# A change to a kernel

A Trainium2 kernel in raw Bass. Each change is traced through the code before it is run; then its result is given, and at the end why.

## The inputs

From the reference program:

~~~python
kernel_name = 'mk_xattn_ffn_d2_seqx_r8_9555c8'
~~~

The reference program's inputs, by name, type and shape:

~~~text
x: float32 [16, 128, 128]
ctx_1024: float32 [16, 77, 128]
L0_ffn_Wq: float32 [4, 128, 128]
L0_ffn_bq: float32 [4, 128]
L0_ffn_Wk: float32 [4, 128, 128]
L0_ffn_bk: float32 [4, 128]
L0_ffn_Wv: float32 [4, 128, 128]
L0_ffn_bv: float32 [4, 128]
L0_ffn_Wg1: float32 [128, 128]
L0_ffn_bg1: float32 [128]
L0_ffn_Wg2: float32 [128, 4]
L0_ffn_bg2: float32 [4]
L0_ffn_Wo: float32 [128, 128]
L0_ffn_bo: float32 [128]
L1_xattn_Wq: float32 [128, 128]
L1_xattn_Wk: float32 [128, 128]
L1_xattn_Wv: float32 [128, 128]
L1_xattn_Wo: float32 [128, 128]
L1_ffn_Wq: float32 [16, 128, 8]
L1_ffn_Wk: float32 [16, 128, 8]
L1_ffn_Wv: float32 [16, 128, 8]
L1_ffn_gate_W: float32 [128, 8]
L1_ffn_W1: float32 [8, 128, 512]
L1_ffn_b1: float32 [8, 512]
L1_ffn_W2: float32 [8, 512, 128]
L1_ffn_b2: float32 [8, 128]
L1_ffn_ln1_g: float32 [128]
L1_ffn_ln1_b: float32 [128]
L1_ffn_ln2_g: float32 [128]
L1_ffn_ln2_b: float32 [128]
~~~

## The kernel

This version passes the check below. Parts that the changes do not touch are left out, as marked.

~~~python
from contextlib import ExitStack
import numpy as np
import concourse.bass as bass
from concourse import mybir
F32 = mybir.dt.float32
F16 = mybir.dt.float16
ALU = mybir.AluOpType
ACT = mybir.ActivationFunctionType
X_AXIS = mybir.AxisListType.X
B, T, D, NKC = 16, 128, 128, 77
NH, HD = 16, 8
E0, E1, FF = 4, 8, 512
GROUP = 4
NS = 2
LANES = 2 * NS
SPS = GROUP // NS
W = SPS * T
NG = B // GROUP
CH = FF // 128
UNITS = E1 * CH
NQ = 4
NT = NH // NQ
VW = HD + 1
EPS = 1e-5
KEYS = {"B": T, "C": NKC, "D": T}
SCALE = {"B": HD ** -0.5, "C": HD ** -0.5, "D": D ** -0.5}
MASKED = -60000.0
PACK = (("ident", 128), ("w0", E0 * 3 * D), ("wg1", D), ("wo0", D), ("wq", D), ("wqp", D), ("wk", D), ("wkp", D),
        ("wv", D), ("wo1", D), ("dq", D), ("dk", D), ("dv", D), ("wg2", E0), ("gate", E1), ("bg1", 1),
        ("b0", 3 * E0), ("b1", UNITS), ("cos", T), ("sin", T), ("triL0", SPS * E0 * E0), ("triU0", SPS * E0 * E0),
        ("triL1", SPS * E1 * E1), ("triU1", SPS * E1 * E1))
PACK_AT, PACK_W = {}, 0
for _n, _w in PACK:
    PACK_AT[_n] = (PACK_W, PACK_W + _w)
    PACK_W += _w
ROWS = (("g1", D), ("b1", D), ("g2", D), ("b2", D), ("bg2", E0))
ROWS_AT, ROWS_W = {}, 0
for _n, _w in ROWS:
    ROWS_AT[_n] = (ROWS_W, ROWS_W + _w)
    ROWS_W += _w
HALF = (("ident16", 128), ("maskS", NT * T), ("maskST", NT * T), ("ones", NT * W), ("zeros", NT * W))
HALF_AT, HALF_W = {}, 0
for _n, _w in HALF:
    HALF_AT[_n] = (HALF_W, HALF_W + _w)
    HALF_W += _w
HOPS = (("ctxT", "A.xT", "A.s", "A.pT", "A.o", "B.xT", "B.hid", "B.lg", "B.qk", "B.v", "B.mt", "C.k", "C.v",
         "B.pv", "B.oT", "B.wo"),
        ("C.xT", "C.q", "C.mt", "C.pv", "C.oT", "C.wo",
         "D.xT", "D.qk", "D.v", "D.mt", "D.pv", "D.yT", "D.lg", "D.cT"))
NORMS = (("A", "B"), ("C", "D", "D2"))
LAYERS = (("B",), ("C", "D"))
UPP = SPS * NQ
LOW_DVE = (1, 3, 5)
BANKS, RING = 2, 4
STACK_DMAS = 3 * NT + 1
MAX_DMAS = NT
def way(half):
    def hop(t, name):
        return t, ("hop", name)
    def units(kind, t, L):
        return [(t + n * PITCH, (kind, L, n)) for n in range(UPP)]
    def exps(t, L):
        return (units("E", t, L) + units("PV", t + LAG, L)
                + [(t + PITCH * (n + 1) + 0.6, ("low", L, n)) for n in range(UPP)])
    def norm(t, n):
        return [(t, ("ln1", n)), (t + 2, ("ln2", n))]
    if half == 0:
        return ([(-4, ("load",)), hop(0, "ctxT")] + norm(0, "A")
                + [hop(3, "A.xT"), hop(4.5, "A.s"), hop(7, "A.pT"), hop(8.5, "A.o")] + norm(10, "B")
                + [hop(13, "B.xT"), hop(14.5, "B.hid"), hop(16, "B.lg"), hop(23, "B.qk"), (25, ("stack", "B")),
                   hop(26, "B.v")] + units("M", 37, "B") + [hop(46, "B.mt"), hop(48, "C.k"), hop(50, "C.v")]
                + exps(53, "B") + [hop(66, "B.pv"), hop(67.5, "B.oT"), hop(69, "B.wo")])
    return (norm(0, "C") + [hop(3, "C.xT"), hop(4.5, "C.q"), (8, ("stack", "C"))] + units("M", 19, "C")
            + [hop(28, "C.mt")] + exps(34, "C") + [hop(47, "C.pv"), hop(48.5, "C.oT"), hop(50, "C.wo")]
            + norm(51.5, "D") + [hop(54.5, "D.xT"), hop(56, "D.qk"), (58, ("stack", "D")), hop(59, "D.v")]
            + units("M", 70, "D") + [hop(79, "D.mt")] + exps(85, "D") + [hop(98, "D.pv")] + norm(99.5, "D2")
            + [(102.5, ("y",)), hop(104, "D.yT"), hop(105.5, "D.lg"), hop(109, "D.cT")])
def schedule():
    due = []
    for lane in range(LANES):
        for t, st in way(lane // NS):
            t += START[lane]
            due.append((t % PERIOD, lane // NS + int(t // PERIOD), (st[0], lane) + st[1:]))
    t = MOE_START
    due.append((t, 2, ("moe_start",)))
    for n in range(UNITS):
        due.append((t + (MOE_END - t) * (n + 0.5) / UNITS, 2, ("moe", n)))
    due.append((MOE_END, 2, ("moe_end",)))
    due.sort(key=lambda d: d[0])
    return [d[1:] for d in due]
PERIOD = 115.0
START = (7.0, 19.0, 0.0, 12.0)
PITCH = 1.0
LAG = 3.5
MOE_START, MOE_END = 8.5, 102.0
STEPS = schedule()
def numbers():
    counts = {"bank": 0, "E": 0, "low dve": 0, "low pool": 0}
    table = [{} for _ in range(NG)]
    for it in range(NG + 2):
        before = dict(counts)
        for age, st in STEPS:
            if 0 <= it - age < NG and st[0] in ("M", "E", "low"):
                kinds = {"M": ("bank",), "E": ("bank", "E"),
                         "low": ("low dve" if st[-1] in LOW_DVE else "low pool",)}[st[0]]
                for kind in kinds:
                    table[it - age][(kind,) + st] = counts[kind]
                    counts[kind] += 1
        if it == 2:
            per = {kind: counts[kind] - before[kind] for kind in counts}
    return table, per
NUMBERS, PER_ITERATION = numbers()
N_CONST = 7
LINKS = 102
def build(nc, x, ctx, pack, rows, half, w1, w2, b2, bo, out):
    with ExitStack() as stack:
        def sb(name, shape, dt=F32):
            return stack.enter_context(nc.sbuf_tensor(name, shape, dt))
        def sem(name):
            return stack.enter_context(nc.semaphore(name))
        def per_lane(make, name, *a):
            return [make(f"{name}{s}", *a) for s in range(LANES)]
        def first(make, name, *a):
            return [make(f"{name}{s}", *a) for s in range(NS)] + [None] * NS
        def second(make, name, *a):
            return [None] * NS + [make(f"{name}{s}", *a) for s in range(NS, LANES)]
# ... lines 127 to 136 left out
        neghalf = sb("neghalf", [128, GROUP])
        def P(name, rows_=128):
            a, b = PACK_AT[name]
            return pk[0:rows_, a:b]
        def R(name):
            a, b = ROWS_AT[name]
            return rw[:, a:b]
        def H(name):
            a, b = HALF_AT[name]
            return hf[:, a:b]
# ... lines 147 to 163 left out
        hid = first(sb, "hid", [128, SPS])
        hidw = first(sb, "hidw", [128, SPS, 128])
        lg = per_lane(sb, "lg", [128, SPS * E1])
# ... lines 167 to 182 left out
        hl = per_lane(sb, "hl", [128, 4, W], F16)
        hlC = first(sb, "hlC", [128, 4, W], F16)
        qk = per_lane(sb, "qk", [128, 2, NT, W], F16)
# ... lines 186 to 194 left out
        oT = per_lane(sb, "oT", [128, W])
# ... lines 196 to 202 left out
        yT = second(sb, "yT", [128, W])
        combT = second(sb, "combT", [E1, W])
        ring = RING * NT * T
        def in_ring(view):
            return view.rearrange("p (r w) -> p r w", r=RING)
# ... lines 208 to 223 left out
        bk = [stack.enter_context(nc.psum_tensor(f"bk{i}", [128, NT * T], F32)) for i in range(BANKS)]
        mb = [stack.enter_context(nc.psum_tensor(f"mb{i}", [128, 512], F32)) for i in range(LANES)]
        ub = stack.enter_context(nc.psum_tensor("ub", [128, GROUP * T], F32))
        db = stack.enter_context(nc.psum_tensor("db", [128, GROUP * D], F32))
        s_const = sem("s_const")
        s_w1hi, s_w1lo = sem("s_w1hi"), sem("s_w1lo")
        s_init_dve, s_init_pool = sem("s_init_dve"), sem("s_init_pool")
        s_ones = sem("s_ones")
        s_loaded = first(sem, "s_loaded")
        s_hop = per_lane(sem, "s_hop")
        s_read = per_lane(sem, "s_read")
        s_ve = per_lane(sem, "s_ve")
        s_rstd = per_lane(sem, "s_rstd")
        s_xn = per_lane(sem, "s_xn")
        s_nmA = first(sem, "s_nmA")
        s_hidw = first(sem, "s_hidw")
        s_lsub = per_lane(sem, "s_lsub")
        s_lexp = per_lane(sem, "s_lexp")
        s_wc = first(sem, "s_wc")
        s_qkf = first(sem, "s_qkf")
        s_hi = per_lane(sem, "s_hi")
        s_hl = per_lane(sem, "s_hl")
        s_stack = per_lane(sem, "s_stack")
        s_vhi = per_lane(sem, "s_vhi")
        s_m8 = per_lane(sem, "s_m8")
        s_max = per_lane(sem, "s_max")
        s_on = per_lane(sem, "s_on")
        s_xnb = second(sem, "s_xnb")
        s_y = second(sem, "s_y")
        s_base = second(sem, "s_base")
        s_comb = second(sem, "s_comb")
        s_full = [sem(f"s_full{i}") for i in range(BANKS)]
        s_free = [sem(f"s_free{i}") for i in range(BANKS)]
# ... lines 257 to 265 left out
        c_pool, c_poolF = sem("c_pool"), sem("c_poolF")
        def after(eng, s, value):
            if not (isinstance(value, int) and value <= 0):
                eng.wait_ge(s, value)
        def turn(lists, g, name):
            items = next(l for l in lists if name in l)
            return g * len(items) + items.index(name) + 1
        def hop(g, name):
            return turn(HOPS, g, name)
        def read(g, name):
            return hop(g, name) + 1
        def layer(g, L):
            return turn(LAYERS, g, L)
        def norm(g, N):
            return turn(NORMS, g, N)
        def values(s, L):
            return (vhiC[s % NS], vloC[s % NS]) if L == "C" else (vhi[s], vlo[s])
        def value_heads(t):
            return t[:, :, :, 0:HD].rearrange("p i h e -> p (i h) e")
        def bank_heads(bank, L):
            return bank[0:KEYS[L], 0:W].rearrange("p (n e) -> p n e", e=HD)
        def exp_unit(count, s, L, u):
            unit = ("E", s, L, u)
            return count("E", unit, RING)[0], count("E", unit)[1]
        def low_part(eng, count, st, done):
            _, s, L, u = st
            p, n = exp_unit(count, s, L, u)
            eng.wait_ge(s_exp, n + 1)
            nk = KEYS[L]
            eng.tensor_tensor(plo[0:nk, p, :], probs[0:nk, p, :], phi[0:nk, p, :], ALU.subtract
                              ).then_inc(done, 1)
        def run(eng, step, begin=None):
            def once(it):
                if begin:
                    begin(it)
                for age, st in STEPS:
                    if isinstance(it, int) and not 0 <= it - age < NG:
                        continue
                    def count(kind, unit, ring=1):
                        if isinstance(it, int):
                            n = NUMBERS[it - age][(kind,) + unit]
                            return n % ring, n // ring
                        n, per = NUMBERS[2 - age][(kind,) + unit], PER_ITERATION[kind]
                        assert NUMBERS[3 - age][(kind,) + unit] == n + per and per % ring == 0
                        return n % ring, it * (per // ring) + (n // ring - 2 * (per // ring))
                    step(it - age if age else it, count, st)
            for it in (0, 1):
                once(it)
            with eng.Fori(2, NG) as it:
                once(it)
            for it in (NG, NG + 1):
                once(it)
        block = stack.enter_context(nc.Block())
        @block.sync
        def _(sp):
            for dst, src in ((pk, pack), (hf, half), (w1f, w1), (w2f, w2), (b2f, b2), (bof, bo)):
                sp.dma_start(dst[:], src).then_inc(s_const, 16)
            sp.dma_start(rw[:], rows.partition_broadcast(128)).then_inc(s_const, 16)
            sp.wait_ge(s_const, N_CONST * 16)
            for s in range(LANES):
                sp.dma_start(qk[s][3:128:4, 1, :, :], H("ones")[0:32].rearrange("p (t w) -> p t w", t=NT)
                             ).then_inc(s_ones, 16)
            def step(g, count, st):
                kind = st[0]
                if kind == "load":
                    s = st[1]
                    after(sp, s_read[s], read(g - 1, "A.o"))
                    sp.sem_inc(s_passed[1], 1)
                    b0 = g * GROUP + s * SPS
                    sp.dma_start(xin[s][:], x[bass.ds(b0, SPS)].rearrange("b t d -> t b d")
                                 ).then_inc(s_loaded[s], 16)
                    sp.dma_start(cin[s][:], ctx[bass.ds(b0, SPS)].rearrange("b t d -> t b d")
                                 ).then_inc(s_loaded[s], 16)
                elif kind == "stack":
                    _, s, L = st
                    sp.wait_ge(s_hl[s], layer(g, L))
                    src = hlC[s - NS] if L == "C" else hl[s]
                    for t in range(NT):
                        rows_ = slice(32 * t, 32 * t + 32)
                        for r, pick in enumerate((src[rows_, 0:4:2, :], src[rows_, 0:4:3, :], src[rows_, 1:3, :])):
                            sp.dma_start(qk[s][r:128:4, :, t, :], pick).then_inc(s_stack[s], 16)
                    sp.dma_start(qk[s][3:128:4, 0, :, :], H("zeros")[0:32].rearrange("p (t w) -> p t w", t=NT)
                                 ).then_inc(s_stack[s], 16)
                elif kind == "hop" and st[2].endswith("mt"):
                    _, s, h = st
                    sp.wait_ge(s_read[s], read(g, h))
                    for t in range(NT):
                        sp.dma_start(qk[s][3:128:4, 0, t, :], mT[s][32 * t:32 * t + 32, :]
                                     ).then_inc(s_max[s], 16)
                elif kind == "moe_end":
                    sp.wait_ge(s_outb, g + 2)
                    sp.sem_inc(s_passed[1], 1)
                    sp.dma_start(out[bass.ds(g * GROUP, GROUP)].rearrange("b t d -> t b d"), outb[:]
                                 ).then_inc(s_store, 16)
            run(sp, step)
            sp.wait_ge(s_store, 1 + 16 * NG)
        @block.tensor
        def _(pe):
            mm = pe.matmul
            ident, ident16 = P("ident"), H("ident16")
            def hop_step(g, s, h):
                bank = mb[s]
                pe.wait_ge(s_read[s], hop(g, h))
                if h == "ctxT":
                    pe.wait_ge(s_loaded[s], 32 * (g + 1))
                    for i in range(SPS):
                        last = pe.transpose(bank[:, i * NKC:(i + 1) * NKC], cin[s][:, i, :], P("ident", NKC)[:, 0:NKC])
                elif h in ("A.xT", "B.xT", "C.xT", "D.xT"):
                    N = h[0]
                    pe.wait_ge(s_xn[s], norm(g, N))
                    src = xnD[s] if N == "D" else xn[s]
                    for i in range(SPS):
# ... lines 378 to 420 left out
                elif h.endswith("mt"):
                    pe.wait_ge(s_m8[s], layer(g, h[0]) * SPS)
                    half_bank = bank[:].bitcast(F16)
                    for i in range(SPS):
                        last = pe.transpose(half_bank[:, i * T:(i + 1) * T],
                                            m8[s][:, i, :, :].rearrange("p h e -> p (h e)"), ident16)
                elif h.endswith("oT"):
                    pe.wait_ge(s_on[s], layer(g, h[0]))
                    for i in range(SPS):
                        last = pe.transpose(bank[:, i * T:(i + 1) * T], on[s][:, i, :], ident)
# ... lines 431 to 445 left out
                    pe.wait_ge(s_comb[s], g + 1)
                    for i in range(SPS):
                        last = pe.transpose(bank[0:E1, i * T:(i + 1) * T], comb[:, (s - NS) * SPS + i, :], ident)
                last.then_inc(s_hop[s], 1)
            def stack_rows(s, n, q, t, i, width):
                return qk[s][32 * q:32 * q + 32, n, t, i * T:i * T + width]
            def weighted(g, count, s, L, u):
                i, q = divmod(u, NQ)
                if u == 0:
                    pe.wait_ge(s_read[s], hop(g, L + ".pv"))
                    if L == "C":
                        pe.wait_ge(s_read[s - NS], read(g, "C.v"))
                p, n = exp_unit(count, s, L, u)
                pe.wait_ge(s_exp, n + 1)
                if u in LOW_DVE:
                    pe.wait_ge(s_lodve, count("low dve", ("low", s, L, u))[1] + 1)
                else:
                    pe.wait_ge(s_lopool, count("low pool", ("low", s, L, u))[1] + 1)
                nk = KEYS[L]
                v_hi, v_lo = values(s, L)
                for t in range(NT):
                    h = NQ * t + q
                    o = mb[s][:, (i * NH + h) * VW:(i * NH + h + 1) * VW]
                    high, low = (e[0:nk, p, t * T:(t + 1) * T] for e in (phi, plo))
                    mm(o, high, v_hi[0:nk, i, h, :], start=True, stop=False)
                    mm(o, high, v_lo[0:nk, i, h, :], start=False, stop=False)
                    last = mm(o, low, v_hi[0:nk, i, h, :], start=False, stop=True)
                last.then_inc(s_pv, 1)
            def scores(g, count, st, q_first):
                _, s, L, u = st
                i, q = divmod(u, NQ)
                nk = KEYS[L]
                b, j = count("bank", st, BANKS)
                pe.wait_ge(s_free[b], j + 1)
                for t in range(NT):
                    qs, ks = stack_rows(s, 0, q, t, i, T), stack_rows(s, 1, q, t, i, nk)
                    o = bk[b][:, t * nk:(t + 1) * nk] if q_first else bk[b][0:nk, t * T:(t + 1) * T]
                    last = mm(o, qs if q_first else ks, ks if q_first else qs, start=L != "D" or t == 0,
                              stop=L != "D")
                if L == "D":
                    last = mm(bk[b][:], ident16, H("maskS" if q_first else "maskST"), start=False, stop=True)
                last.then_inc(s_full[b], 1)
            def down(g, k):
                e, c = divmod(k, CH)
                if c == 0:
                    pe.wait_ge(s_acc, g * (E1 + 1) + e + 2)
                pe.wait_ge(s_relu, g * UNITS + k + 2)
                for i in range(GROUP):
                    last = mm(db[:, i * D:(i + 1) * D], hT[:, k % 2, i * T:(i + 1) * T], w2f[:, k, :],
                              start=c == 0 and i == 0, stop=c == CH - 1, skip_group_check=True)
                last.then_inc(s_down, 1)
            def step(g, count, st):
                kind = st[0]
                if kind == "hop" and not st[2].endswith("pv"):
                    hop_step(g, st[1], st[2])
                elif kind == "M":
                    _, s, L, u = st
                    if u == 0:
                        pe.wait_ge(s_stack[s], layer(g, L) * 16 * STACK_DMAS)
                    scores(g, count, st, True)
                elif kind == "E":
                    _, s, L, u = st
                    if u == 0:
                        pe.wait_ge(s_max[s], layer(g, L) * 16 * MAX_DMAS)
                    scores(g, count, st, False)
                elif kind == "PV":
                    weighted(g, count, *st[1:])
                elif kind == "moe_start":
                    pe.wait_ge(s_acc, g * (E1 + 1) + 1)
                    for i in range(GROUP):
                        s = NS + i // SPS
                        if i % SPS == 0:
                            pe.wait_ge(s_read[s], read(g, "D.cT"))
                        last = mm(db[:, i * D:(i + 1) * D], combT[s][:, (i % SPS) * T:(i % SPS + 1) * T], b2f[:],
                                  start=True, stop=True)
                    last.then_inc(s_accinit, 1)
                    pe.wait_ge(s_y16, NS * (g + 1))
                elif kind == "moe":
                    k = st[1]
                    pe.wait_ge(s_relu, g * UNITS + k + 1)
                    a, b = k * 128, (k + 1) * 128
                    mm(ub[:], w1hi[:, a:b], yhi[:], start=True, stop=False)
                    mm(ub[:], w1hi[:, a:b], ylo[:], start=False, stop=False)
                    mm(ub[:], w1lo[:, a:b], yhi[:], start=False, stop=True).then_inc(s_up, 1)
                    if k:
                        down(g, k - 1)
                elif kind == "moe_end":
                    down(g, UNITS - 1)
            pe.wait_ge(s_const, N_CONST * 16)
            pe.wait_ge(s_w1lo, 1)
            pe.wait_ge(s_w1hi, 1)
            pe.wait_ge(s_init_dve, 1)
            pe.wait_ge(s_init_pool, 1)
            pe.wait_ge(s_ones, 16 * LANES)
            run(pe, step)
        @block.scalar
        def _(act):
            def hop_step(g, s, h):
                bank = mb[s]
                if h not in ("ctxT", "A.xT", "A.s", "A.pT", "C.v", "B.xT", "B.hid", "B.lg", "B.qk", "B.v", "B.mt",
                             "C.xT", "C.mt", "C.oT", "D.xT", "D.qk", "D.v", "D.mt", "D.yT", "D.lg"):
                    return
                if h in ("B.lg", "D.lg"):
                    n = SPS * (E0 if h == "B.lg" else E1)
                    act.wait_ge(s_lsub[s], g + 1)
                    act.activation(lexp[s][:, 0:n], lsub[s][:, 0:n], ACT.Exp).then_inc(s_lexp[s], 1)
                    return
                if h == "B.qk":
                    act.wait_ge(s_qkf[s], g + 1)
                    act.activation(hl[s][:, 0:4:2, :], qkf[s][:], ACT.Copy).then_inc(s_hi[s], 1)
                    return
                act.wait_ge(s_hop[s], hop(g, h))
                if h == "A.s":
                    act.wait_ge(s_nmA[s], g + 1)
                    for i in range(SPS):
                        last = act.activation(pA[s][:, i, :], bank[:, i * NKC:(i + 1) * NKC], ACT.Exp,
                                              bias=nmA[s][:, i:i + 1], accum_out=sumA[s][:, i:i + 1])
                elif h == "ctxT":
                    last = act.activation(ctxT[s][:], bank[:, 0:SPS * NKC], ACT.Copy)
                elif h == "B.xT":
                    for i in range(SPS):
                        last = act.activation(xnT[s][:, i * T:(i + 1) * T], bank[:, i * T:(i + 1) * T], ACT.Copy,
                                              accum_out=pooled[s][:, i:i + 1])
                elif h in ("A.xT", "C.xT", "D.xT"):
                    last = act.activation(xnT[s][:], bank[:, 0:W], ACT.Copy)
                elif h == "A.pT":
                    last = act.activation(pAT[s][:], bank[0:NKC, 0:W], ACT.Copy)
                elif h == "B.hid":
                    last = act.activation(hid[s][:], bank[:, 0:SPS], ACT.Relu, bias=P("bg1"), scale=1.0 / T)
                elif h in ("B.v", "D.v", "C.v"):
                    act.activation(value_heads(values(s, h[0])[0]), bank_heads(bank, h[0]), ACT.Copy
                                   ).then_inc(s_vhi[s], 1)
                    return
                elif h.endswith("mt"):
                    last = act.activation(mT[s][:], bank[:].bitcast(F16)[:, 0:W], ACT.Copy)
                elif h == "C.oT":
                    last = act.activation(oT[s][:], bank[:, 0:W], ACT.Copy)
                elif h == "D.qk":
                    act.activation(hl[s][:, 0:4:2, :], bank[:].rearrange("p (n w) -> p n w", n=2), ACT.Copy
                                   ).then_inc(s_hi[s], 1)
                    return
                elif h == "D.yT":
                    last = act.activation(yT[s][:], bank[:, 0:W], ACT.Copy)
                last.then_inc(s_read[s], 1)
            def step(g, count, st):
                kind = st[0]
                if kind == "hop":
                    hop_step(g, st[1], st[2])
                elif kind == "E":
                    _, s, L, u = st
                    nk = KEYS[L]
                    b, j = count("bank", st, BANKS)
                    p, n = exp_unit(count, s, L, u)
                    act.wait_ge(s_full[b], j + 1)
                    act.wait_ge(s_pv, n + 1)
                    act.activation(probs[0:nk, p, :], bk[b][0:nk, :], ACT.Exp, scale=SCALE[L]
                                   ).then_inc(s_free[b], 1)
                    act.wait_ge(s_free[b], j + 2)
                    act.activation(phi[0:nk, p, :], probs[0:nk, p, :], ACT.Copy).then_inc(s_exp, 1)
                elif kind == "moe":
                    k = st[1]
                    act.wait_ge(s_up, g * UNITS + k + 1)
                    act.wait_ge(s_down, g * UNITS + k + 1)
                    act.activation(hT[:, k % 2, :], ub[:], ACT.Relu, bias=P("b1")[:, k:k + 1]).then_inc(s_relu, 1)
            act.wait_ge(s_const, N_CONST * 16)
            act.wait_ge(s_init_dve, 1)
            run(act, step)
        @block.vector
        def _(dve):
            links = {"made": 0, "before": 0, "n": 0}
            def link(ins):
                links["n"] += 1
                ins.then_inc(c_dve, 1)
                dve.wait_ge(c_dve, links["before"] + links["n"])
            def top2(g, s, bank, E, dst, bias, triL, triU):
                n = SPS * E
                def v3(t):
                    return t[:, 0:n].rearrange("p (i e) -> p i e", i=SPS)
# ... lines 624 to 628 left out
                else:
                    ins = dve.tensor_copy(lg3, src)
                ins.then_inc(s_read[s], 1)
                dve.wait_ge(s_read[s], read(g, "B.lg" if E == E0 else "D.lg"))
                link(dve.tensor_reduce(lmax[s][:], lg3, X_AXIS, ALU.max))
                dve.tensor_tensor(sub3, lg3, lmax[s][:].unsqueeze(2).to_broadcast((128, SPS, E)),
# ... lines 635 to 653 left out
            def rope(g, s, h, n, hi, lo):
                bank = mb[s]
                dve.wait_ge(s_hop[s], hop(g, h))
                def v3(t):
                    return t[:, 0:SPS * n].rearrange("p (i w) -> p i w", i=SPS)
                cos = P("cos")[:, 0:n].unsqueeze(1).to_broadcast((128, SPS, n))
                sin = P("sin")[:, 0:n].unsqueeze(1).to_broadcast((128, SPS, n))
                dve.tensor_tensor(v3(rope1[s]), v3(bank), cos, ALU.mult)
                dve.tensor_tensor(v3(rope2[s]), bank[:, 256:256 + SPS * n].rearrange("p (i w) -> p i w", i=SPS), sin,
                                  ALU.mult).then_inc(s_read[s], 1)
                dve.wait_ge(s_read[s], read(g, h))
                link(dve.tensor_tensor(qkf[s][:, 0, 0:SPS * n], rope1[s][:, 0:SPS * n], rope2[s][:, 0:SPS * n],
                                          ALU.add))
                link(dve.tensor_copy(hi, v3(qkf[s][:, 0, :])))
                return dve.tensor_tensor(lo, v3(qkf[s][:, 0, :]), hi, ALU.subtract)
            def hop_step(g, count, s, h):
                bank = mb[s]
                halves = bank[:].rearrange("p (n w) -> p n w", n=2)
                if h == "A.s":
                    dve.wait_ge(s_hop[s], hop(g, h))
                    dve.tensor_reduce(nmA[s][:], bank[:, 0:SPS * NKC].rearrange("p (i k) -> p i k", i=SPS), X_AXIS,
                                      ALU.max, negate=True).then_inc(s_nmA[s], 1)
                elif h == "A.o":
                    dve.wait_ge(s_hop[s], hop(g, h))
                    link(dve.reciprocal(rinvA[s][:], sumA[s][:]))
                    for i in range(SPS):
                        last = dve.scalar_tensor_tensor(out=xs[s][:, i, :], in0=bank[:, i * D:(i + 1) * D],
                                                        scalar=rinvA[s][:, i:i + 1], in1=xin[s][:, i, :],
                                                        op0=ALU.mult, op1=ALU.add)
                    last.then_inc(s_read[s], 1)
                elif h == "C.k":
                    after(dve, s_stack[s + NS], layer(g - 1, "C") * 16 * STACK_DMAS)
                    k4 = hlC[s][:, 2:4, :].rearrange("p n (i w) -> p n i w", i=SPS)
                    link(rope(g, s, h, NKC, k4[:, 0, :, 0:NKC], k4[:, 1, :, 0:NKC]))
                elif h == "C.q":
                    q4 = hlC[s - NS][:, 0:2, :].rearrange("p n (i w) -> p n i w", i=SPS)
                    rope(g, s, h, T, q4[:, 0], q4[:, 1]).then_inc(s_hl[s], 1)
                elif h == "B.hid":
                    dve.wait_ge(s_read[s], read(g, h))
                    dve.tensor_copy(hidw[s][:], hid[s][:].unsqueeze(2).to_broadcast((128, SPS, 128))
                                    ).then_inc(s_hidw[s], 1)
                elif h == "B.lg":
                    dve.wait_ge(s_hop[s], hop(g, h))
                    link(top2(g, s, bank, E0, gw[s][:], R("bg2"), P("triL0"), P("triU0")))
                    w0 = P("w0").rearrange("p (e w) -> p e w", e=E0)
                    for e in range(E0):
# ... lines 700 to 707 left out
                        if e < E0 - 1:
                            link(ins)
                    ins.then_inc(s_wc[s], 1)
                    b0 = P("b0").rearrange("p (n e) -> p n e", n=3)
                    for n in range(3):
# ... lines 713 to 717 left out
                elif h == "B.qk":
                    dve.wait_ge(s_hop[s], hop(g, h))
                    dve.tensor_tensor(qkf[s][:].rearrange("p n (i w) -> p (n i) w", i=SPS),
                                      bank[:].rearrange("p (m w) -> p m w", w=T),
# ... lines 722 to 726 left out
                    dve.tensor_tensor(hl[s][:, 1:4:2, :], qkf[s][:], hl[s][:, 0:4:2, :], ALU.subtract
                                      ).then_inc(s_hl[s], 1)
                elif h == "D.qk":
                    dve.wait_ge(s_hi[s], g + 1)
# ... lines 731 to 776 left out
            def take_up(g, e):
                dve.wait_ge(s_down, g * UNITS + (e + 1) * CH + 2)
                for i in range(GROUP):
                    last = dve.scalar_tensor_tensor(out=acc[:, i, :], in0=db[:, i * D:(i + 1) * D],
                                                    scalar=comb[:, i, e:e + 1], in1=acc[:, i, :],
                                                    op0=ALU.mult, op1=ALU.add)
                last.then_inc(s_acc, 1)
                dve.wait_ge(s_acc, g * (E1 + 1) + e + 3)
            def norm_source(s, N):
                return {"A": xin[s], "B": xs[s], "C": xm[s - NS], "D": xs[s], "D2": on[s]}[N]
            def step(g, count, st):
                kind = st[0]
                if kind == "ln1":
# ... lines 790 to 796 left out
                    elif N == "C":
                        dve.wait_ge(s_read[s - NS], read(g, "B.wo"))
                    else:
                        dve.wait_ge(s_read[s], read(g, "C.wo"))
                    src = norm_source(s, N)
                    for i in range(SPS):
# ... lines 803 to 807 left out
                    link(ins)
                    dve.tensor_scalar(ve[s][:], mv[s][:, :, 1], EPS, None, ALU.add).then_inc(s_ve[s], 1)
                elif kind == "ln2":
                    _, s, N = st
                    dve.wait_ge(s_rstd[s], norm(g, N))
                    src = norm_source(s, N)
                    dst = {"D": xnD, "D2": z}.get(N, xn)[s]
# ... lines 815 to 818 left out
                elif kind == "y":
                    s = st[1]
                    dve.wait_ge(s_xn[s], norm(g, "D2"))
                    link(dve.tensor_tensor(zg[s][:], z[s][:], R("g1").unsqueeze(1).to_broadcast((128, SPS, D)),
                                              ALU.mult))
                    dve.wait_ge(s_xnb[s], g + 1)
                    dve.tensor_tensor(y[s][:], zg[s][:], xnb[s][:], ALU.add).then_inc(s_y[s], 1)
                elif kind == "M":
                    _, s, L, u = st
                    i, q = divmod(u, NQ)
                    nk = KEYS[L]
                    b, j = count("bank", st, BANKS)
                    dve.wait_ge(s_full[b], j + 1)
                    dve.tensor_reduce(negmax[s][:, i, q:NH:NQ], bk[b][:, 0:NT * nk].rearrange(
                        "p (t k) -> p t k", t=NT), X_AXIS, ALU.max, negate=True).then_inc(s_free[b], 1)
                    if q == NQ - 1:
                        dve.wait_ge(s_free[b], j + 2)
                        link(dve.tensor_copy(m8[s][:, i, :, 0], negmax[s][:, i, :]))
                        dve.tensor_tensor(m8[s][:, i, :, 1], negmax[s][:, i, :], m8[s][:, i, :, 0], ALU.subtract
                                          ).then_inc(s_m8[s], 1)
                elif kind == "low" and st[3] in LOW_DVE:
                    low_part(dve, count, st, s_lodve)
                elif kind == "hop":
                    hop_step(g, count, st[1], st[2])
                elif kind == "moe_start":
                    dve.wait_ge(s_accinit, g + 1)
                    dve.tensor_copy(acc[:].rearrange("p i d -> p (i d)"), db[:]).then_inc(s_acc, 1)
# ... lines 846 to 850 left out
                elif kind == "moe_end":
# ... lines 852 to 858 left out
                    link(ins)
                    dve.tensor_scalar(veF[:], mvF[:, :, 1], EPS, None, ALU.add).then_inc(s_veF, 1)
                    dve.wait_ge(s_rstdF, g + 1)
                    for i in range(GROUP):
                        last = dve.tensor_scalar(zF[:, i, :], acc[:, i, :], mvF[:, i, 0:1], rstdF[:, i:i + 1],
                                                 ALU.subtract, ALU.mult)
                    last.then_inc(s_zF, 1)
            def begin(it):
                if isinstance(it, int) and it == NG:
                    assert links["n"] == LINKS, links
                    links["made"] += (NG - 2) * LINKS
                else:
                    links["made"] += links["n"]
                links["before"] = links["made"] if isinstance(it, int) else it * LINKS + (links["made"] - 2 * LINKS)
                links["n"] = 0
# ... lines 874 to 893 left out
        def _(pool):
            pool.memset(neghalf[:], -0.5).then_inc(s_init_pool, 1)
            pool.wait_ge(s_init_pool, 1)
            pool.sem_inc(s_pv, RING)
            pool.sem_inc(s_relu, 1)
            pool.sem_inc(s_down, 2)
            pool.sem_inc(s_store, 1)
            pool.sem_inc(s_outb, 1)
            pool.wait_ge(s_const, N_CONST * 16)
            def step(g, count, st):
                kind = st[0]
                if kind == "ln1":
                    _, s, N = st
                    pool.wait_ge(s_ve[s], norm(g, N))
                    pool.tensor_tensor(rstd[s][:], ve[s][:], neghalf[:, 0:SPS], ALU.pow).then_inc(s_rstd[s], 1)
                elif kind == "stack" and st[2] == "D":
                    s = st[1]
                    pool.wait_ge(s_xn[s], norm(g, "D"))
                    pool.tensor_tensor(xnb[s][:], xnD[s][:], R("b1").unsqueeze(1).to_broadcast((128, SPS, D)),
                                       ALU.add).then_inc(s_xnb[s], 1)
                elif kind == "low" and st[3] not in LOW_DVE:
                    low_part(pool, count, st, s_lopool)
                elif kind == "y":
                    s = st[1]
                    pool.wait_ge(s_y[s], g + 1)
                    pool.wait_ge(s_read[s], read(g, "C.wo"))
                    pool.tensor_tensor(xy[s][:], xs[s][:], y[s][:], ALU.add).then_inc(c_pool, 1)
                    pool.wait_ge(c_pool, NS * g + s - NS + 1)
                    pool.wait_ge(s_outb, g + 1)
                    pool.tensor_tensor(base[s][:], xy[s][:], R("b2").unsqueeze(1).to_broadcast((128, SPS, D)),
                                       ALU.add).then_inc(s_base[s], 1)
                elif kind == "moe_end":
                    pool.wait_ge(s_veF, g + 1)
                    pool.tensor_tensor(rstdF[:], veF[:], neghalf[:], ALU.pow).then_inc(s_rstdF, 1)
                    pool.wait_ge(s_zF, g + 1)
                    pool.tensor_tensor(zgF[:], zF[:], R("g2").unsqueeze(1).to_broadcast((128, GROUP, D)),
                                       ALU.mult).then_inc(c_poolF, 1)
                    pool.wait_ge(c_poolF, g + 1)
                    pool.wait_ge(s_store, 16 * g + 1)
                    for s in range(NS):
                        pool.wait_ge(s_base[s + NS], g + 1)
                        a, b = s * SPS, (s + 1) * SPS
                        last = pool.tensor_tensor(outb[:, a:b, :], zgF[:, a:b, :], base[s + NS][:], ALU.add)
                    last.then_inc(s_outb, 1)
            run(pool, step)
def kernel(**inputs):
# ... lines 940 to 945 left out
    angle = np.outer(np.arange(T, dtype=f32), inv_freq).astype(f32)
    cos = np.tile(np.cos(angle).T, (2 * NH, 1)).astype(f32)
    sin = np.concatenate([-np.sin(angle).T, np.sin(angle).T])
    sin = np.tile(sin, (NH, 1)).astype(f32)
    low = np.tri(T, dtype=bool)
    mask = np.where(low, 0.0, MASKED).astype(np.float16)
    ones = np.zeros((128, NT * W), np.float16)
    ones[[i for i in range(32) if i % 8 < 2]] = 1.0
    half = {"ident16": np.eye(128, dtype=np.float16), "maskS": np.tile(mask, (1, NT)),
            "maskST": np.tile(mask.T, (1, NT)), "ones": ones, "zeros": np.zeros((128, NT * W), np.float16)}
    def tri(E, upper):
        m = np.triu(np.ones((E, E), f32), 1) if upper else np.tril(np.ones((E, E), f32), -1)
        return np.tile(m.reshape(1, -1), (128, SPS))
    w0 = np.stack([a[f"L0_ffn_W{n}"] for n in "qkv"], 2).transpose(1, 0, 2, 3).reshape(D, -1)
    b0 = np.stack([a[f"L0_ffn_b{n}"] for n in "qkv"], 0).transpose(2, 0, 1).reshape(D, -1)
    def heads(w):
        return w.transpose(1, 0, 2).reshape(D, D)
    pack = {"ident": np.eye(128, dtype=f32), "w0": w0, "wg1": a["L0_ffn_Wg1"], "wo0": a["L0_ffn_Wo"],
            "wq": a["L1_xattn_Wq"].T, "wqp": a["L1_xattn_Wq"][swap].T,
            "wk": a["L1_xattn_Wk"].T, "wkp": a["L1_xattn_Wk"][swap].T,
            "wv": a["L1_xattn_Wv"].T, "wo1": a["L1_xattn_Wo"].T,
            "dq": heads(a["L1_ffn_Wq"]), "dk": heads(a["L1_ffn_Wk"]), "dv": heads(a["L1_ffn_Wv"]),
            "wg2": a["L0_ffn_Wg2"], "gate": a["L1_ffn_gate_W"], "bg1": a["L0_ffn_bg1"].reshape(-1, 1), "b0": b0,
            "b1": a["L1_ffn_b1"].reshape(UNITS, 128).T, "cos": cos, "sin": sin,
# ... lines 970 to 983 left out
    args = {n: nc.dram_tensor(f"in_{n}", v.shape, mybir.dt.from_np(v.dtype), kind="ExternalInput").ap()
            for n, v in arrays.items()}
    out = nc.dram_tensor("out", (B, T, D), F32, kind="ExternalOutput").ap()
# ... lines 987 to 990 left out
~~~

## The check

Each version is built for the chip and then run in the instruction-level simulator with its race detector on. The run must end, and the outputs must be finite and agree with the reference within bounds. A version can fail by a data race, a semaphore race, a deadlock, NaN or inf, wrong values, a read of memory that it has not written, or a refusal by the build. The simulator fills memory that was never written with NaN and refuses most reads of bytes that still belong to an earlier tile.

## Change 1, to the kernel above

~~~diff
--- before.py
+++ after.py
@@ -27,7 +27,7 @@
 MASKED = -60000.0
 PACK = (("ident", 128), ("w0", E0 * 3 * D), ("wg1", D), ("wo0", D), ("wq", D), ("wqp", D), ("wk", D), ("wkp", D),
         ("wv", D), ("wo1", D), ("dq", D), ("dk", D), ("dv", D), ("wg2", E0), ("gate", E1), ("bg1", 1),
-        ("b0", 3 * E0), ("b1", UNITS), ("cos", T), ("sin", T), ("triL0", SPS * E0 * E0), ("triU0", SPS * E0 * E0),
+        ("b0", 3 * E0), ("ones", 1), ("b1", UNITS), ("cos", T), ("sin", T), ("triL0", SPS * E0 * E0), ("triU0", SPS * E0 * E0),
         ("triL1", SPS * E1 * E1), ("triU1", SPS * E1 * E1))
 PACK_AT, PACK_W = {}, 0
 for _n, _w in PACK:
@@ -38,7 +38,7 @@
 for _n, _w in ROWS:
     ROWS_AT[_n] = (ROWS_W, ROWS_W + _w)
     ROWS_W += _w
-HALF = (("ident16", 128), ("maskS", NT * T), ("maskST", NT * T), ("ones", NT * W), ("zeros", NT * W))
+HALF = (("ident16", 128), ("maskS", NT * T), ("maskST", NT * T), ("pick", NT * 4 * 128))
 HALF_AT, HALF_W = {}, 0
 for _n, _w in HALF:
     HALF_AT[_n] = (HALF_W, HALF_W + _w)
@@ -52,7 +52,8 @@
 UPP = SPS * NQ
 LOW_DVE = (1, 3, 5)
 BANKS, RING = 2, 4
-STACK_DMAS = 3 * NT + 1
+STACKINGS = 4
+STACK_DVE = (1,)
 MAX_DMAS = NT
 def way(half):
     def hop(t, name):
@@ -64,17 +65,19 @@
                 + [(t + PITCH * (n + 1) + 0.6, ("low", L, n)) for n in range(UPP)])
     def norm(t, n):
         return [(t, ("ln1", n)), (t + 2, ("ln2", n))]
+    def stack(t, L):
+        return [(t + 0.8 * n, ("stack", L, n)) for n in range(STACKINGS)]
     if half == 0:
         return ([(-4, ("load",)), hop(0, "ctxT")] + norm(0, "A")
                 + [hop(3, "A.xT"), hop(4.5, "A.s"), hop(7, "A.pT"), hop(8.5, "A.o")] + norm(10, "B")
-                + [hop(13, "B.xT"), hop(14.5, "B.hid"), hop(16, "B.lg"), hop(23, "B.qk"), (25, ("stack", "B")),
-                   hop(26, "B.v")] + units("M", 37, "B") + [hop(46, "B.mt"), hop(48, "C.k"), hop(50, "C.v")]
-                + exps(53, "B") + [hop(66, "B.pv"), hop(67.5, "B.oT"), hop(69, "B.wo")])
-    return (norm(0, "C") + [hop(3, "C.xT"), hop(4.5, "C.q"), (8, ("stack", "C"))] + units("M", 19, "C")
-            + [hop(28, "C.mt")] + exps(34, "C") + [hop(47, "C.pv"), hop(48.5, "C.oT"), hop(50, "C.wo")]
-            + norm(51.5, "D") + [hop(54.5, "D.xT"), hop(56, "D.qk"), (58, ("stack", "D")), hop(59, "D.v")]
-            + units("M", 70, "D") + [hop(79, "D.mt")] + exps(85, "D") + [hop(98, "D.pv")] + norm(99.5, "D2")
-            + [(102.5, ("y",)), hop(104, "D.yT"), hop(105.5, "D.lg"), hop(109, "D.cT")])
+                + [hop(13, "B.xT"), hop(14.5, "B.hid"), hop(16, "B.lg"), hop(23, "B.qk")] + stack(25, "B")
+                + [hop(28, "B.v")] + units("M", 29, "B") + [hop(38, "B.mt"), hop(40, "C.k"), hop(42, "C.v")]
+                + exps(43, "B") + [hop(55.5, "B.pv"), hop(57, "B.oT"), hop(58.5, "B.wo")])
+    return (norm(0, "C") + [hop(3, "C.xT"), hop(4.5, "C.q")] + stack(7, "C") + units("M", 11, "C")
+            + [hop(20, "C.mt")] + exps(25, "C") + [hop(37.5, "C.pv"), hop(39, "C.oT"), hop(40.5, "C.wo")]
+            + norm(42, "D") + [hop(45, "D.xT"), hop(46.5, "D.qk")] + stack(48.5, "D") + [hop(51.5, "D.v")]
+            + units("M", 52, "D") + [hop(61, "D.mt")] + exps(66, "D") + [hop(78.5, "D.pv")] + norm(80, "D2")
+            + [(83, ("y",)), hop(84.5, "D.yT"), hop(86, "D.lg"), hop(90, "D.cT")])
 def schedule():
     due = []
     for lane in range(LANES):
@@ -88,11 +91,11 @@
     due.append((MOE_END, 2, ("moe_end",)))
     due.sort(key=lambda d: d[0])
     return [d[1:] for d in due]
-PERIOD = 115.0
-START = (7.0, 19.0, 0.0, 12.0)
+PERIOD = 95.0
+START = (9.0, 21.0, 0.0, 12.0)
 PITCH = 1.0
 LAG = 3.5
-MOE_START, MOE_END = 8.5, 102.0
+MOE_START, MOE_END = 9.5, 81.0
 STEPS = schedule()
 def numbers():
     counts = {"bank": 0, "E": 0, "low dve": 0, "low pool": 0}
@@ -100,8 +103,8 @@
     for it in range(NG + 2):
         before = dict(counts)
         for age, st in STEPS:
-            if 0 <= it - age < NG and st[0] in ("M", "E", "low"):
-                kinds = {"M": ("bank",), "E": ("bank", "E"),
+            if 0 <= it - age < NG and st[0] in ("stack", "M", "E", "low"):
+                kinds = {"stack": ("bank",), "M": ("bank",), "E": ("bank", "E"),
                          "low": ("low dve" if st[-1] in LOW_DVE else "low pool",)}[st[0]]
                 for kind in kinds:
                     table[it - age][(kind,) + st] = counts[kind]
@@ -228,7 +231,6 @@
         s_const = sem("s_const")
         s_w1hi, s_w1lo = sem("s_w1hi"), sem("s_w1lo")
         s_init_dve, s_init_pool = sem("s_init_dve"), sem("s_init_pool")
-        s_ones = sem("s_ones")
         s_loaded = first(sem, "s_loaded")
         s_hop = per_lane(sem, "s_hop")
         s_read = per_lane(sem, "s_read")
@@ -243,7 +245,6 @@
         s_qkf = first(sem, "s_qkf")
         s_hi = per_lane(sem, "s_hi")
         s_hl = per_lane(sem, "s_hl")
-        s_stack = per_lane(sem, "s_stack")
         s_vhi = per_lane(sem, "s_vhi")
         s_m8 = per_lane(sem, "s_m8")
         s_max = per_lane(sem, "s_max")
@@ -284,6 +285,8 @@
             return t[:, :, :, 0:HD].rearrange("p i h e -> p (i h) e")
         def bank_heads(bank, L):
             return bank[0:KEYS[L], 0:W].rearrange("p (n e) -> p n e", e=HD)
+        def stack_part(s, u):
+            return qk[s][:, u // 2, u % 2 * 2:u % 2 * 2 + 2, :].rearrange("p t w -> p (t w)")
         def exp_unit(count, s, L, u):
             unit = ("E", s, L, u)
             return count("E", unit, RING)[0], count("E", unit)[1]
@@ -322,9 +325,6 @@
                 sp.dma_start(dst[:], src).then_inc(s_const, 16)
             sp.dma_start(rw[:], rows.partition_broadcast(128)).then_inc(s_const, 16)
             sp.wait_ge(s_const, N_CONST * 16)
-            for s in range(LANES):
-                sp.dma_start(qk[s][3:128:4, 1, :, :], H("ones")[0:32].rearrange("p (t w) -> p t w", t=NT)
-                             ).then_inc(s_ones, 16)
             def step(g, count, st):
                 kind = st[0]
                 if kind == "load":
@@ -336,16 +336,6 @@
                                  ).then_inc(s_loaded[s], 16)
                     sp.dma_start(cin[s][:], ctx[bass.ds(b0, SPS)].rearrange("b t d -> t b d")
                                  ).then_inc(s_loaded[s], 16)
-                elif kind == "stack":
-                    _, s, L = st
-                    sp.wait_ge(s_hl[s], layer(g, L))
-                    src = hlC[s - NS] if L == "C" else hl[s]
-                    for t in range(NT):
-                        rows_ = slice(32 * t, 32 * t + 32)
-                        for r, pick in enumerate((src[rows_, 0:4:2, :], src[rows_, 0:4:3, :], src[rows_, 1:3, :])):
-                            sp.dma_start(qk[s][r:128:4, :, t, :], pick).then_inc(s_stack[s], 16)
-                    sp.dma_start(qk[s][3:128:4, 0, :, :], H("zeros")[0:32].rearrange("p (t w) -> p t w", t=NT)
-                                 ).then_inc(s_stack[s], 16)
                 elif kind == "hop" and st[2].endswith("mt"):
                     _, s, h = st
                     sp.wait_ge(s_read[s], read(g, h))
@@ -449,6 +439,21 @@
                 last.then_inc(s_hop[s], 1)
             def stack_rows(s, n, q, t, i, width):
                 return qk[s][32 * q:32 * q + 32, n, t, i * T:i * T + width]
+            def stacking(g, count, st):
+                _, s, L, u = st
+                n, t0 = u // 2, u % 2 * 2
+                if u == 0:
+                    pe.wait_ge(s_hl[s], layer(g, L))
+                src = hlC[s - NS] if L == "C" else hl[s]
+                b, j = count("bank", st, BANKS)
+                pe.wait_ge(s_free[b], j + 1)
+                for t in (t0, t0 + 1):
+                    for part in range(2):
+                        m = t * 4 + 2 * n + part
+                        pick = H("pick")[:, m * 128:(m + 1) * 128]
+                        last = mm(bk[b][:, (t - t0) * W:(t - t0 + 1) * W], pick, src[:, 2 * n + part, :],
+                                  start=part == 0, stop=part == 1)
+                last.then_inc(s_full[b], 1)
             def weighted(g, count, s, L, u):
                 i, q = divmod(u, NQ)
                 if u == 0:
@@ -498,10 +503,14 @@
                 kind = st[0]
                 if kind == "hop" and not st[2].endswith("pv"):
                     hop_step(g, st[1], st[2])
+                elif kind == "stack":
+                    stacking(g, count, st)
                 elif kind == "M":
                     _, s, L, u = st
                     if u == 0:
-                        pe.wait_ge(s_stack[s], layer(g, L) * 16 * STACK_DMAS)
+                        for n in range(STACKINGS - BANKS, STACKINGS):
+                            b, j = count("bank", ("stack", s, L, n), BANKS)
+                            pe.wait_ge(s_free[b], j + 2)
                     scores(g, count, st, True)
                 elif kind == "E":
                     _, s, L, u = st
@@ -536,7 +545,6 @@
             pe.wait_ge(s_w1hi, 1)
             pe.wait_ge(s_init_dve, 1)
             pe.wait_ge(s_init_pool, 1)
-            pe.wait_ge(s_ones, 16 * LANES)
             run(pe, step)
         @block.scalar
         def _(act):
@@ -591,6 +599,15 @@
                 kind = st[0]
                 if kind == "hop":
                     hop_step(g, st[1], st[2])
+                elif kind == "stack" and st[3] not in STACK_DVE:
+                    _, s, L, u = st
+                    b, j = count("bank", st, BANKS)
+                    act.wait_ge(s_full[b], j + 1)
+                    if u < 2:
+                        ins = act.activation(stack_part(s, u), bk[b][:], ACT.Copy)
+                    else:
+                        ins = act.activation(stack_part(s, u), bk[b][:], ACT.Identity, bias=P("ones"))
+                    ins.then_inc(s_free[b], 1)
                 elif kind == "E":
                     _, s, L, u = st
                     nk = KEYS[L]
@@ -682,7 +699,6 @@
                                                         op0=ALU.mult, op1=ALU.add)
                     last.then_inc(s_read[s], 1)
                 elif h == "C.k":
-                    after(dve, s_stack[s + NS], layer(g - 1, "C") * 16 * STACK_DMAS)
                     k4 = hlC[s][:, 2:4, :].rearrange("p n (i w) -> p n i w", i=SPS)
                     link(rope(g, s, h, NKC, k4[:, 0, :, 0:NKC], k4[:, 1, :, 0:NKC]))
                 elif h == "C.q":
@@ -836,6 +852,10 @@
                         link(dve.tensor_copy(m8[s][:, i, :, 0], negmax[s][:, i, :]))
                         dve.tensor_tensor(m8[s][:, i, :, 1], negmax[s][:, i, :], m8[s][:, i, :, 0], ALU.subtract
                                           ).then_inc(s_m8[s], 1)
+                elif kind == "stack" and st[3] in STACK_DVE:
+                    b, j = count("bank", st, BANKS)
+                    dve.wait_ge(s_full[b], j + 1)
+                    dve.tensor_copy(stack_part(st[1], st[3]), bk[b][:]).then_inc(s_free[b], 1)
                 elif kind == "low" and st[3] in LOW_DVE:
                     low_part(dve, count, st, s_lodve)
                 elif kind == "hop":
@@ -906,7 +926,7 @@
                     _, s, N = st
                     pool.wait_ge(s_ve[s], norm(g, N))
                     pool.tensor_tensor(rstd[s][:], ve[s][:], neghalf[:, 0:SPS], ALU.pow).then_inc(s_rstd[s], 1)
-                elif kind == "stack" and st[2] == "D":
+                elif kind == "stack" and st[2:] == ("D", 0):
                     s = st[1]
                     pool.wait_ge(s_xn[s], norm(g, "D"))
                     pool.tensor_tensor(xnb[s][:], xnD[s][:], R("b1").unsqueeze(1).to_broadcast((128, SPS, D)),
@@ -949,10 +969,14 @@
     sin = np.tile(sin, (NH, 1)).astype(f32)
     low = np.tri(T, dtype=bool)
     mask = np.where(low, 0.0, MASKED).astype(np.float16)
-    ones = np.zeros((128, NT * W), np.float16)
-    ones[[i for i in range(32) if i % 8 < 2]] = 1.0
+    pick = np.zeros((128, NT, 4, 128), np.float16)
+    for part, places in enumerate(((0, 1), (2,), (0, 2), (1,))):
+        for r in places:
+            for row in range(128):
+                pick[row, row // 32, part, 4 * (row % 32) + r] = 1.0
+    ones = np.array([[float(p % 4 == 3 and p // 4 % HD < 2)] for p in range(128)], f32)
     half = {"ident16": np.eye(128, dtype=np.float16), "maskS": np.tile(mask, (1, NT)),
-            "maskST": np.tile(mask.T, (1, NT)), "ones": ones, "zeros": np.zeros((128, NT * W), np.float16)}
+            "maskST": np.tile(mask.T, (1, NT)), "pick": pick.reshape(128, -1)}
     def tri(E, upper):
         m = np.triu(np.ones((E, E), f32), 1) if upper else np.tril(np.ones((E, E), f32), -1)
         return np.tile(m.reshape(1, -1), (128, SPS))
@@ -960,7 +984,7 @@
     b0 = np.stack([a[f"L0_ffn_b{n}"] for n in "qkv"], 0).transpose(2, 0, 1).reshape(D, -1)
     def heads(w):
         return w.transpose(1, 0, 2).reshape(D, D)
-    pack = {"ident": np.eye(128, dtype=f32), "w0": w0, "wg1": a["L0_ffn_Wg1"], "wo0": a["L0_ffn_Wo"],
+    pack = {"ident": np.eye(128, dtype=f32), "ones": ones, "w0": w0, "wg1": a["L0_ffn_Wg1"], "wo0": a["L0_ffn_Wo"],
             "wq": a["L1_xattn_Wq"].T, "wqp": a["L1_xattn_Wq"][swap].T,
             "wk": a["L1_xattn_Wk"].T, "wkp": a["L1_xattn_Wk"][swap].T,
             "wv": a["L1_xattn_Wv"].T, "wo1": a["L1_xattn_Wo"].T,
~~~

### Trace

1. Hunks in order.
- PACK gains `("ones", 1)`. HALF swaps `ones` and `zeros` for `pick` (2048 columns replacing 2·NT·W = 2048).
- `STACKINGS = 4`, `STACK_DVE = (1,)`. `way` splits each stack into four units and moves nearly every time.
- PERIOD 115 → 95, START (9, 21, 0, 12), MoE window 9.5..81.
- `numbers()` gives stack units a `bank` number. `s_ones` and `s_stack` go, with their waits on PE and DVE.
- `stack_part` is a view of qk. SP loses the ones and stack DMAs.
- PE gains `stacking` into bk, and `M` unit 0 waits on `s_free`.
- ACT and DVE drain bk into qk. The pool's xnb step fires on stack unit 0.
- The host builds `pick` and `ones`.

2. `pick` and `ones`. PE computes pick.T @ src with columns `4 * (row % 32) + r`. Places (0,1) and (2,) serve the q hi and lo parts, and (0,2) and (1,) serve k. The removed DMAs gave r=0 (q hi, k hi), r=1 (q hi, k lo), r=2 (q lo, k hi), which is the same layout. Row r=3 of q becomes 0. Row r=3 of k becomes the bias `p % 4 == 3 and p // 4 % HD < 2`, matching the old `i % 8 < 2` with i = p // 4. Units 2 and 3 (n = 1) take that bias, so the k side gets it. Values agree.

3. Legality. fp16 by fp16 matmuls write fp32 bk at 256-column halves of a 512-column bank. Each half's group closes (`stop=part == 1`) before the next one's start clears the bits, and the next group does not add onto the first half. ACT and DVE read PSUM and write SBUF, which the Trainium skill allows. `P("ones")` is a [128,1] fp32 bias loaded under `s_const`, which ACT waits for before `run`.

4. Does a stack drain overwrite qk that PE still reads? The drain waits `s_full[b]` from the stacking matmul. The Trainium skill says matmuls complete in program order, so earlier score matmuls on that lane are finished. Closed.

5. Does M unit 0 see all four drains? It waits explicitly for units 2 and 3. For an M with bank number c, its own wait covers c-2 and the waits before it cover everything older; units 0 and 1 lie at c-3 or earlier. Closed. The later `mt` DMA into rows 3 of qk follows M through m8, so it is ordered too.

6. Removed waits. `C.k` dropped its wait on `s_stack`. DVE writes hlC for group g after `s_hop` of `C.k`, issued by PE at t = 49 or 61, while the stack of C for group g-1 ran on PE at t = 7 or 19 of the same iteration. PE's in-order completion closes it. hlC columns past NKC in each sample are now streamed through matmul; who first writes them lies in lines left out, so nothing rests on it.

7. Counts. Bank units per iteration are 6 layers × (4 + 8 + 8) = 120, even; E gives 48, a multiple of 4. No bank or E step wraps past 95 (lane 3's last E is at 66 + 7 + 12 = 85), so the ages stay fixed and the assert in `count` holds.

8. The MoE tail. Lane 3's y, yT, lg, cT land at 0, 1.5, 3, 7 with age 2, before `moe_start` at 9.5. Pool's `y` for lane 2 at 83 follows `moe_end` at 81, so `s_outb` reaches g + 1 in program order. Closed.

9. New E windows, mod 95: lane 2 C 25..32, lane 3 C 37..44, lane 0 B 52..59, lane 1 B 43 + 21 = 64..71, lane 2 D 66 + 0 = 66..73, lane 3 D 78..85. Lane 1 B and lane 2 D overlap. Before the change they were 72..79 and 85..92, disjoint. M windows: lane 3 D is 52 + 12 = 64..71, on top of both.

10. Does the four-slot ring survive that overlap? ACT's E holds `act.wait_ge(s_pv, n + 1)` ahead of the activation that does `.then_inc(s_free[b], 1)`. Pool starts `s_pv` at RING = 4, so E number n needs n - 3 PVs complete. Number E locally from 0 at t = 64 (lane 0's last PV is at 62.5, so all earlier PVs precede on PE). E 4 needs the first lane 1 PV, scheduled at 64 + 3.5 = 67.5.

11. PE stream, iteration 1 (the first with lanes 2 and 3), ties in lane order because the sort is stable:
- 64: E1.0 (c0), M3.0 (c1)
- 65: E1.1 (c2), M3.1 (c3)
- 66: E1.2 (c4), E2.0 (c5), M3.2 (c6)
- 67: E1.3 (c7), E2.1 (c8), M3.3 (c9)
- 67.5: PV1.0

E numbers: E1.0 = 0, E1.1 = 1, E1.2 = 2, E2.0 = 3, E1.3 = 4, E2.1 = 5. No stack unit falls between (lane 3's D stack is at 60.5..62.9).

12. Follow the waits. E1.3 at c7 needs the bank of c5 (E number 3), which ACT frees with no PV needed. E2.1 at c8 needs c6, freed by DVE's max. M3.3 at c9 uses the same bank as c7, through `pe.wait_ge(s_free[b], j + 1)`, so it needs ACT's activation of E1.3. That activation is E number 4 and waits for PV1.0, which stands behind M3.3 on the PE queue. ACT waits for PE and PE for ACT.

13. Can anything else release either side? `s_free` for that use is incremented only by ACT's E1.3, and `s_pv` only by `weighted` on PE after the pool's start value. Both queues take their steps in program order, and the Trainium skill limits PE reordering to pulling LDWEIGHTS ahead. No timing avoids the cycle. Iteration 0 lacks lanes 2 and 3, so it gets past this point.

14. Weighing. The stacking by matmul traces clean in values, bank reuse and qk ordering. The schedule change makes two exponent windows overlap with an M window in front of the first PV, and the circular wait in step 12 is certain on every schedule. The forecast is a hang in iteration 1.

Verdict before the run: it deadlocks (chance of passing: 4 in 100).

### Result

The version deadlocked.

~~~text
DeadlockException: Deadlock detected!
simulate(): machine quiescent with 46 timeline(s) still parked — deadlock:
  core 0 I-10627: parked on SemWait { wait: SyncWait { sync_type: semaphore, id: 179, ant_name: Some("s_exp"), wait_mode: sem_ge_imm, wait_value: Some(47), wait_reg: None }, receive_overhead_ns: 35 }
  core 0 I-110: parked on SemWait { wait: SyncWait { sync_type: semaphore, id: 114, ant_name: Some("s_read3"), wait_mode: sem_ge_imm, wait_value: Some(11), wait_reg: None }, receive_overhead_ns: 0 }
  core 0 I-1803: parked on SemWait { wait: SyncWait { sync_type: semaphore, id: 178, ant_name: Some("s_free1"), wait_mode: sem_ge_imm, wait_value: Some(69), wait_reg: None }, receive_overhead_ns: 29 }
[cut]
~~~

## Trying a fix

Step 12 found it. `s_free1` at 69 is PE before M3.3, bank number 137 (128 + 9); `s_exp` at 47 is the low part of E number 46, behind the stuck number 44. A repair needs lane 1's exponent window clear of lane 2's; `START` can supply it.

~~~diff
--- before.py
+++ after.py
@@ -93,5 +93,5 @@
     return [d[1:] for d in due]
 PERIOD = 95.0
-START = (9.0, 21.0, 0.0, 12.0)
+START = (7.0, 15.0, 0.0, 12.0)
 PITCH = 1.0
 LAG = 3.5
~~~

The exponent windows now start at 25, 37, 50, 58, 66 and 78, each at least 8 after the last, so the PV four numbers back always precedes an E. Loads fall at 3 and 11, so no age turns negative; `C.k` at 47 and 55 still follows the C stacks, and counts per iteration stay. The risk is a fault the hang hid, in iteration 1's tail or the dynamic loop; the traced orderings there hold. Chance of passing: 86 in 100.

The patched version passed the check.

The patched version passed, though it was not run on a chip. The pass confirms that moving lanes 0 and 1 ends the hang and that no later fault met this check. The patch cures the fault: each E now follows the PV that frees its slot. It keeps the stacking by matmul and `PERIOD = 95.0`, and gives up the new `START` of those lanes and the overlap of lane 1's and lane 2's exponents. Clear windows are one repair, not a need as the try has it: earlier PV times in `exps` could also put each PV ahead of the wait.

## Why change 1 failed

With four ring slots, the PV of E number n - 4 must stand on PE before any PE step that waits, directly or through a bank or another queue, for E number n. The rule comes from `pool.sem_inc(s_pv, RING)` and `act.wait_ge(s_pv, n + 1)`. Before the change the exponent windows were disjoint, at one E per unit of time, and `LAG` of 3.5 is under 4. A chip would hang too: in-order queues with unsatisfiable waits.

The trace in hindsight. Steps 10 to 12 decided it, and they hold: the ring's start value of 4, the interleaved E numbers, and M3.3 standing ahead of PV1.0. The parked wait of PE confirms the bank numbering, stack units included, up to that point of iteration 1. Step 6 leaves hlC's columns past NKC to left-out lines; the patched version's pass shows that no fault met the check there. The trace named no second fault, and none showed.

To carry over. When a retimed schedule makes two users of one slot ring overlap, number the ring uses in issue order. Check that each slot's releasing step stands, on its in-order queue, before any step of that queue that waits, directly or through other queues, on the slot's next user.
